# A change to a kernel

A Trainium2 kernel in Tile for eight cores. Each change is traced through the code before it is run; then its result is given, and at the end why.

## The inputs

From the reference program:

~~~python
kernel_name = 'mk_cond_seq_d1_seqx_r4_31f89e'
~~~

The reference program's inputs, by name, type and shape, before any split over the cores:

~~~text
x: bfloat16 [8, 512, 256]
cond_2048: bfloat16 [8, 512]
mask_BxSx1_fk1: bfloat16 [8, 512, 1]
L0_cond_ln_w: bfloat16 [256]
L0_cond_ln_b: bfloat16 [256]
L0_cond_Wq: bfloat16 [256, 256]
L0_cond_bq: bfloat16 [256]
L0_cond_Wk: bfloat16 [256, 256]
L0_cond_bk: bfloat16 [256]
L0_cond_Wv: bfloat16 [256, 256]
L0_cond_bv: bfloat16 [256]
L0_cond_W_emb: bfloat16 [512, 512]
L0_cond_b_emb: bfloat16 [512]
L0_cond_ln2_w: bfloat16 [256]
L0_cond_ln2_b: bfloat16 [256]
L0_cond_W_out: bfloat16 [256, 256]
L0_cond_b_out: bfloat16 [256]
~~~

## The kernel

This version passes the check below.

~~~python
from concourse import mybir, bass
from concourse.replica_groups import get_cc_xor_peer_info
BF = mybir.dt.bfloat16
F32 = mybir.dt.float32
I32 = mybir.dt.int32
ALU = mybir.AluOpType
ACTF = mybir.ActivationFunctionType
AX = mybir.AxisListType
ENG = mybir.EngineType
EPS = 1e-5
def input_shard_spec():
    b = ("core_a", "core_b", "hbm")
    return {
        "x": (b, None, None),
        "cond_2048": (b, None),
        "mask_BxSx1_fk1": (b, None, None),
    }
def accumulate(nc, items, start=True, stop=True):
    for i, (o, l, r) in enumerate(items):
        nc.tensor.matmul(o, l, r, start=start and i == 0, stop=stop and i == len(items) - 1)
def kernel(tc, ins, outs):
    nc = tc.nc
    out = outs[0]
    P = "L0_cond_"
    x = ins["x"]
    V, A, T, G, S = nc.vector, nc.scalar, nc.tensor, nc.gpsimd, nc.sync
    with tc.sbuf_pool(name="sb", bufs=1) as sb, tc.tile_pool(
        name="ps", bufs=2, space=bass.MemoryType.PSUM
    ) as ps:
        def tile(shape, dt, name):
            return sb.tile(shape, dt, name=name)
        def bank(shape, dt, tag, name):
            return ps.tile(shape, dt, tag=tag, name=name)
        recv = [tile([128, 8, 256], BF, f"recv{t}") for t in range(4)]
        ot = [tile([128, 256], BF, f"ot{t}") for t in range(4)]
        with tc.manual_schedule(engines={ENG.PE, ENG.DVE, ENG.Activation, ENG.SP, ENG.Pool}):
            xs = [tile([128, 256], BF, "x0"), tile([128, 256], BF, "x1"), tile([128, 2, 256], BF, "x23")]
            xv = x[0].rearrange("(t p) d -> p t d", p=128)
            S.dma_start(out=xs[0][:], in_=xv[:, 0])
            S.dma_start(out=xs[1][:], in_=xv[:, 1])
            S.dma_start(out=xs[2][:], in_=xv[:, 2:4])
            X = [xs[0][:], xs[1][:], xs[2][:, 0], xs[2][:, 1]]
            vr = tile([16, 128], BF, "vr")
            def rows(t, r0, name, n, eng):
                src = ins[name] if name.startswith(P) else ins[name][0]
                eng.dma_start(out=t[r0 : r0 + n, :], in_=src.rearrange("(c p) -> c p", p=128))
            def wload(name, n=2, w=256):
                t = tile([128, n, w], BF, name)
                S.dma_start(out=t[:], in_=ins[P + name].rearrange("(c p) d -> p c d", p=128))
                return t
            def bload(name):
                t = tile([128, 256], BF, name + "_b")
                S.dma_start(out=t[:], in_=ins[P + name].rearrange("(o d) -> o d", o=1).broadcast_to([128, 256]))
                return t
            wz = tile([128, 256], BF, "wz")
            mb = tile([128, 512], BF, "mb")
            V.memset(wz[:], 0.0)
            V.memset(mb[32:64, :], 1.0)
            V.memset(mb[64:128, :], 1.0)
            S.dma_start(out=mb[0:32, :], in_=ins["mask_BxSx1_fk1"][0].rearrange("t o -> o t").broadcast_to([32, 512]))
            Wk = wload("Wk")
            bvb = bload("bv")
            bqb = bload("bq")
            Wv = wload("Wv")
            Wq = wload("Wq")
            We = wload("W_emb", 4, 512)
            Wo = wload("W_out")
            bob = bload("b_out")
            pid = S.partition_id()
            A.preload_act_table(ACTF.Ln)
            rows(vr, 0, P + "ln_w", 2, G)
            rows(vr, 2, P + "ln_b", 2, G)
            rows(vr, 4, "cond_2048", 4, G)
            ident = tile([128, 128], BF, "ident")
            G.memset(ident[:], 0.0)
            G.affine_select(out=ident[:], in_=ident[:], compare_op=ALU.not_equal, fill=1.0,
                            base=0, pattern=[[-1, 128]], channel_multiplier=1)
            rows(vr, 8, P + "b_emb", 4, G)
            rows(vr, 12, P + "ln2_w", 2, G)
            rows(vr, 14, P + "ln2_b", 2, G)
            row0 = tile([128, 128], BF, "row0")
            V.memset(row0[:], 0.0)
            V.memset(row0[0:1, :], 1.0)
            mrow = tile([128, 128], BF, "mrow")
            V.memset(mrow[:], 0.0)
            V.memset(mrow[0:1, :], 1.0e6)
            V.memset(mrow[32:33, :], -1.0e6)
            epsc = tile([128, 1], F32, "epsc")
            V.memset(epsc[:], EPS)
            vs = tile([128, 4, 2, 128], BF, "vs")
            bmask = tile([128, 128], BF, "bmask")
            G.memset(bmask[:], 0.0)
            for h in range(4):
                G.memset(bmask[32 * h : 32 * h + 32, 32 * h : 32 * h + 32], 1.0)
            att = [tile([128, 132], BF, f"att{c}") for c in range(2)]
            for c in range(2):
                G.memset(att[c][:, 128:132], 0.0)
                for h in range(4):
                    G.memset(att[c][32 * h : 32 * h + 32, 128 + h : 129 + h], 1.0)
            wp = bank([128, 256], F32, "D", "wp")
            for i in range(14):
                T.matmul(wp[:], wz[:, 0:128], wz[:], start=True, stop=True)
            mcp = bank([128, 4], F32, "D", "mcp")
            accumulate(nc, [(mcp[:, t : t + 1], mb[:, 128 * t : 128 * t + 128], row0[:, 0:1]) for t in range(4)])
            mc = tile([128, 4], F32, "mc")
            A.copy(mc[:], mcp[:])
            kT = [bank([128, 512], F32, "A", f"kT{c}") for c in range(2)]
            for c in range(2):
                accumulate(nc, [(kT[c][:], mrow[:], mb[:])], stop=False)
            vp = [bank([128, 2, 256], F32, "C", f"vp{h}") for h in range(2)]
            qp = [bank([128, 2, 256], F32, "B", f"qp{h}") for h in range(2)]
            for p, b in ((vp, bvb), (qp, bqb)):
                for h in range(2):
                    accumulate(nc, [(p[h][:, j], row0[:], b[:]) for j in range(2)], stop=False)
            st = tile([128, 4, 6], F32, "st")
            mv = tile([128, 4, 2], F32, "mv")
            V.bn_stats(st[:, 0], X[0])
            V.bn_stats(st[:, 1], X[1])
            V.bn_aggr(mv[:, 0], st[:, 0])
            V.bn_stats(st[:, 2], X[2])
            V.bn_aggr(mv[:, 1], st[:, 1])
            V.bn_stats(st[:, 3], X[3])
            V.bn_aggr(mv[:, 2], st[:, 2])
            V.bn_aggr(mv[:, 3], st[:, 3])
            lnv = tile([128, 4], F32, "lnv")
            rs = tile([128, 4], F32, "rs")
            A.activation(lnv[:], mv[:, :, 1], ACTF.Ln, bias=epsc[:])
            A.activation(rs[:], lnv[:], ACTF.Exp, scale=-0.5)
            nb = tile([128, 1], F32, "nb")
            xn = [tile([128, 256], BF, f"xn{t}") for t in range(4)]
            V.scalar_tensor_tensor(nb[:], mv[:, 3, 0:1], -1.0, rs[:, 3:4], ALU.mult, ALU.mult)
            for t in range(3):
                V.tensor_scalar(xn[t][:], X[t], mv[:, t, 0:1], rs[:, t : t + 1], ALU.subtract, ALU.mult)
            A.activation(xn[3][:], X[3], ACTF.Identity, bias=nb[:], scale=rs[:, 3:4])
            vcp = bank([128, 16], BF, "D", "vcp")
            T.transpose(vcp[:], vr[:], ident[0:16, 0:16])
            vc = tile([128, 16], F32, "vc")
            V.tensor_copy(vc[:], vcp[:])
            xnT = [tile([128, 2, 256], BF, f"xnT{h}") for h in range(2)]
            for h in range(2):
                p = bank([128, 2, 256], BF, "D", f"xp{h}")
                for t in range(2):
                    for c in range(2):
                        T.transpose(p[:, c, 128 * t : 128 * t + 128], xn[2 * h + t][:, 128 * c : 128 * c + 128], ident[:])
                A.activation(xnT[h][:, 0], p[:, 0], ACTF.Identity, bias=vc[:, 2:3], scale=vc[:, 0:1])
                V.tensor_scalar(xnT[h][:, 1], p[:, 1], vc[:, 1:2], vc[:, 3:4], ALU.mult, ALU.add)
            ce = tile([128, 4], F32, "ce")
            A.activation(ce[:], vc[:, 4:8], ACTF.Exp, scale=-1.0)
            G.tensor_scalar(ce[:], ce[:], 1.0, None, ALU.add)
            def lx(t, f):
                return xnT[t // 2][:, f, 128 * (t % 2) : 128 * (t % 2) + 128]
            nk = tile([128, 2], F32, "nk")
            sk = tile([128, 2], F32, "sk")
            rk = tile([128, 2], F32, "rk")
            ekT = [tile([128, 512], BF, f"ekT{c}") for c in range(2)]
            ek = [tile([128, 4, 128], BF, f"ek{c}") for c in range(2)]
            ekp, eqp = {}, {}
            mq = tile([128, 4, 8], BF, "mq")
            eqn = [tile([128, 256], BF, f"eqn{t}") for t in range(4)]
            eqT = [tile([128, 2, 128], BF, f"eqT{t}") for t in range(4)]
            def kmm(c):
                accumulate(nc, [(kT[c][:, 256 * h : 256 * h + 256], Wk[:, f, 128 * c : 128 * c + 128], xnT[h][:, f])
                                for h in range(2) for f in range(2)], start=False)
            def vmm(h):
                accumulate(nc, [(vp[h][:, j], lx(2 * h + j, f), Wv[:, f]) for j in range(2) for f in range(2)], start=False)
            def qmm(h):
                accumulate(nc, [(qp[h][:, j], lx(2 * h + j, f), Wq[:, f]) for j in range(2) for f in range(2)], start=False)
            def vev(t):
                A.activation(vs[:, t], vp[t // 2][:, t % 2].rearrange("p (c l) -> p c l", c=2), ACTF.Copy, scale=mc[:, t : t + 1])
            def kmax(c):
                V.tensor_reduce(nk[:, c : c + 1], kT[c][:], AX.X, ALU.max, negate=True)
            def kexp(c):
                A.activation(ekT[c][:], kT[c][:], ACTF.Exp, bias=nk[:, c : c + 1], accum_out=sk[:, c : c + 1])
            def ktr(c):
                ekp[c] = bank([128, 4, 128], BF, "D", f"ekp{c}")
                for t in range(4):
                    T.transpose(ekp[c][:, t], ekT[c][:, 128 * t : 128 * t + 128], ident[:])
            def qred(h):
                V.tensor_reduce(mq[:, 2 * h : 2 * h + 2, :].rearrange("p t h -> p (t h)"),
                                qp[h][:].rearrange("p t (h d) -> p (t h) d", d=32), AX.X, ALU.max, negate=True)
            def qsub(h):
                for j in range(2):
                    t = 2 * h + j
                    T.matmul(qp[h][:, j].rearrange("p (h d) -> p h d", d=32), ident[:],
                             mq[:, t, :].unsqueeze(2).to_broadcast([128, 8, 32]), start=False, stop=j == 1, skip_group_check=True)
            def qexp(t):
                A.activation(eqn[t][:], qp[t // 2][:, t % 2], ACTF.Exp)
            def qtr(t):
                eqp[t] = bank([128, 2, 128], BF, "C", f"eqp{t}")
                for c in range(2):
                    T.transpose(eqp[t][:, c], eqn[t][:, 128 * c : 128 * c + 128], ident[:])
            def attmm(c):
                ap = bank([128, 128], F32, "A", f"ap{c}")
                for t in range(4):
                    T.matmul(ap[:], ek[c][:, t], vs[:, t, c], start=t == 0, stop=t == 3)
                return ap
            def attev(c, ap):
                V.scalar_tensor_tensor(att[c][:, 0:128], ap[:], rk[:, c : c + 1], bmask[:], ALU.mult, ALU.mult)
            yps, ys, mvs, r2s, yTs, ops = {}, {}, {}, {}, {}, {}
            def ymm(t):
                yps[t] = bank([128, 2, 132], F32, "A", f"yp{t}")
                accumulate(nc, [(yps[t][:, c], eqT[t][:, c], att[c][:]) for c in range(2)])
            def opre(t):
                ops[t] = bank([128, 256], F32, "B", f"op{t}")
                accumulate(nc, [(ops[t][:], ident[:], X[t]), (ops[t][:], row0[:], bob[:])], stop=False)
            def ystat(t):
                yp = yps[t]
                rq = tile([128, 2, 4], F32, f"rq{t}")
                V.reciprocal(rq[:], yp[:, :, 128:132])
                y = tile([128, 2, 4, 32], BF, f"y{t}")
                V.tensor_tensor(y[:], yp[:, :, 0:128].rearrange("p c (h d) -> p c h d", d=32),
                                rq[:].unsqueeze(3).to_broadcast([128, 2, 4, 32]), ALU.mult)
                ys[t] = y[:].rearrange("p c h d -> p (c h d)")
                yst = tile([128, 6], F32, f"yst{t}")
                mvs[t] = tile([128, 2], F32, f"ymv{t}")
                V.bn_stats(yst[:], ys[t])
                V.bn_aggr(mvs[t][:], yst[:])
            def yrs(t):
                r2s[t] = tile([128, 1], F32, f"yr{t}")
                v, y, s, q = (tile([128, 1], F32, f"{n}{t}") for n in ("nv", "ny", "ns", "nq"))
                V.tensor_scalar(v[:], mvs[t][:, 1:2], EPS, None, ALU.add)
                V.tensor_scalar(y[:].bitcast(I32), v[:].bitcast(I32), -0.5, 1597463007.0, ALU.mult, ALU.add)
                V.tensor_scalar(s[:], v[:], y[:], y[:], ALU.mult, ALU.mult)
                V.tensor_scalar(q[:], s[:], 0.375, -1.25, ALU.mult, ALU.add)
                V.tensor_scalar(q[:], q[:], s[:], 1.875, ALU.mult, ALU.add)
                V.tensor_tensor(r2s[t][:], q[:], y[:], ALU.mult)
            def ynorm(t):
                yn = tile([128, 256], BF, f"yn{t}")
                V.tensor_scalar(yn[:], ys[t], mvs[t][:, 0:1], r2s[t][:], ALU.subtract, ALU.mult)
                yTs[t] = bank([128, 2, 128], BF, "D", f"yT{t}")
                for c in range(2):
                    T.transpose(yTs[t][:, c], yn[:, 128 * c : 128 * c + 128], ident[:])
            def tail(t):
                hT = tile([128, 2, 128], BF, f"hT{t}")
                for c in range(2):
                    A.activation(hT[:, c], yTs[t][:, c], ACTF.Silu, bias=Bb[:, c : c + 1], scale=Aa[:, c : c + 1])
                accumulate(nc, [(ops[t][:], hT[:, c], Wo[:, c]) for c in range(2)], start=False)
                A.copy(ot[t][:], ops[t][:])
            kmm(0)
            kmax(0)
            vmm(0)
            vev(0)
            kmm(1)
            kmax(1)
            vev(1)
            kexp(0)
            qmm(0)
            vmm(1)
            ktr(0)
            qred(0)
            V.tensor_copy(ek[0][:], ekp[0][:])
            vev(2)
            kexp(1)
            qsub(0)
            qmm(1)
            ktr(1)
            vev(3)
            A.copy(ek[1][:], ekp[1][:])
            V.reciprocal(rk[:], sk[:])
            ap0 = attmm(0)
            ap1 = attmm(1)
            attev(0, ap0)
            qexp(0)
            qtr(0)
            A.copy(eqT[0][:], eqp[0][:])
            qexp(1)
            qtr(1)
            attev(1, ap1)
            ymm(0)
            qred(1)
            qsub(1)
            ystat(0)
            A.copy(eqT[1][:], eqp[1][:])
            qexp(2)
            qexp(3)
            A.preload_act_table(ACTF.Silu)
            cr = tile([128, 4], F32, "cr")
            cs = tile([128, 4], BF, "cs")
            em = tile([128, 4], F32, "em")
            e1 = tile([128, 2], F32, "e1")
            Aa = tile([128, 2], F32, "Aa")
            Bb = tile([128, 2], F32, "Bb")
            V.reciprocal(cr[:], ce[:])
            G.tensor_tensor(cs[:], vc[:, 4:8], cr[:], ALU.mult)
            ep = bank([128, 4], F32, "D", "ep")
            accumulate(nc, [(ep[:, j : j + 1], We[:, f, 128 * j : 128 * j + 128], cs[:, f : f + 1])
                            for j in range(4) for f in range(4)])
            V.tensor_tensor(em[:], ep[:], vc[:, 8:12], ALU.add)
            G.tensor_scalar(e1[:], em[:, 0:2], 1.0, None, ALU.add)
            G.tensor_tensor(Aa[:], e1[:], vc[:, 12:14], ALU.mult)
            G.tensor_tensor(Bb[:], e1[:], vc[:, 14:16], ALU.mult)
            G.tensor_tensor(Bb[:], Bb[:], em[:, 2:4], ALU.add)
            ymm(1)
            opre(0)
            yrs(0)
            ynorm(0)
            qtr(2)
            A.copy(eqT[2][:], eqp[2][:])
            ystat(1)
            tail(0)
            ymm(2)
            opre(1)
            yrs(1)
            ynorm(1)
            qtr(3)
            A.copy(eqT[3][:], eqp[3][:])
            ystat(2)
            tail(1)
            ymm(3)
            opre(2)
            yrs(2)
            ynorm(2)
            ystat(3)
            tail(2)
            opre(3)
            yrs(3)
            ynorm(3)
            tail(3)
        with tc.collective(
            replica_groups=[list(range(8))], shared_outs=[r[:] for r in recv], sems=4
        ) as cc:
            for arm in tc.SwitchCoreId([mybir.EngineType.Pool], n=128):
                rank = arm.logical % 8
                if rank == 0:
                    cc.wait_entry_barrier(synchronizes=[r[:] for r in recv])
                    tot = 0
                    for r in range(1, 8):
                        info = get_cc_xor_peer_info(arm.logical, r, node_id_4=arm.node_id_4)
                        tot += bin(info.peer_dma_mask).count("1")
                    for t in range(4):
                        cc.wait_inc(cc.sems[t], tot, acquire=[recv[t][:]])
                else:
                    info = get_cc_xor_peer_info(arm.logical, rank, node_id_4=arm.node_id_4)
                    for t in range(4):
                        cc.remote_dma(recv[t][:, rank, :], ot[t][:], remote_sem=cc.sems[t], pid=info.peer_pid,
                                      routing_id=info.peer_routing_id, dma_engine_mask=info.peer_dma_mask)
        with tc.If(pid == 0):
            for t in range(4):
                ov = out[:, 128 * t : 128 * t + 128, :].rearrange("b p d -> p b d")
                S.dma_start(out=ov[:, 0], in_=ot[t][:])
                S.dma_start(out=ov[:, 1:8], in_=recv[t][:, 1:8])
~~~

## The check

Each version is built for the chip and then run in the instruction-level simulator with its race detector on. The run must end, and the outputs must be finite and agree with the reference within bounds. A version can fail by a data race, a semaphore race, a deadlock, NaN or inf, wrong values, a read of memory that it has not written, or a refusal by the build. The simulator fills memory that was never written with NaN and refuses most reads of bytes that still belong to an earlier tile. Tile gives a tile its slot at its first write; tiles of one tag take their slots in the order in which the code first writes them, while other ready work may be reordered; a deadlock over slots is found when the kernel is built.

## Change 1, to the kernel above

~~~diff
--- before.py
+++ after.py
@@ -15,9 +15,25 @@
         "cond_2048": (b, None),
         "mask_BxSx1_fk1": (b, None, None),
     }
-def accumulate(nc, items, start=True, stop=True):
+def accumulate(nc, items, start=True, stop=True, reopen=False):
     for i, (o, l, r) in enumerate(items):
-        nc.tensor.matmul(o, l, r, start=start and i == 0, stop=stop and i == len(items) - 1)
+        nc.tensor.matmul(o, l, r, start=start and i == 0, stop=stop and i == len(items) - 1, skip_group_check=reopen)
+ORDER = """
+st_.V.0 st_.V.1 ag.V.0 ag.V.1 st_.V.2 ln.A.0 mcp.P st_.V.3 kmask.P.0 ex.A.0 mc_.A ag.V.2 ag.V.3 kmask.P.1
+xn_.V.1 ln.A.1 xn_.V.0 xT.P.1 ex.A.1 vcp.P xn_.V.3 xT.P.0 vb.P.1 vc_.A xn_.V.2 xev.A.0.0 xT.P.3 xev.V.0.1
+xT.P.2 vb.P.0 ce_.A xev.A.1.0 xev.V.1.1 kmm.P.1.0 G_.G.0 vmm.P.0 vmm.P.1 cr_.V kmm.P.1.1 G_.G.1 vev.A.1 qb.P.0
+kmax.V.1 kmm.P.0.0 vev.A.0 kmm.P.0.1 qmm.P.0 kmax.V.0 qmm.P.1 kexp.A.1 vmm.P.2 vmm.P.3 qred.V.1 qb.P.1
+kexp.A.0 qred.V.0 ktr.P.1 qmm.P.2 vev.V.2 ekev.A.1 ktr.P.0 vev.V.3 qmm.P.3 ekev.A.0 qsub.P.0 qsub.P.1 qred.V.3
+attmm.P.1 qexp.A.0 qred.V.2 attmm.P.0 qexp.A.1 arec.V.1 qtr.P.0 vcp2.P arec.V.0 aev.V.1 qtr.P.1 eqev.A.0
+qsub.P.2 aev.V.0 qsub.P.3 eqev.A.1 vc2_.V qexp.A.3 ymm.P.0 ymm.P.1 qexp.A.2 yrec.V.0 qtr.P.3 yrec.V.1 ep.P
+ymul.V.0 eqev.A.3 ymul.V.1 opre.P.0 ysq.A.0 em_.V qtr.P.2 yu.V.0 ymean.V.0 ymm.P.3 ysq.A.1 yu.V.1 G_.G.2
+opre.P.3 c.V.0.0 ymean.V.1 c.V.0.1 load.A yrec.V.3 opre.P.1 c.V.0.2 c.V.0.3 c.V.1.0 c.V.0.4 c.V.1.1 yn_.V.0
+c.V.1.2 yTr.P.0 eqev.A.2 c.V.1.3 ymul.V.3 sil.A.0.0 c.V.1.4 ymm.P.2 opre.P.2 yn_.V.1 sil.A.0.1 yu.V.3 om.P.0.0
+yrec.V.2 ysq.A.3 ymean.V.3 om.P.0.1 ymul.V.2 yTr.P.1 oev.A.0 c.V.3.0 yu.V.2 c.V.3.1 sil.A.1.0 c.V.3.2
+sil.A.1.1 c.V.3.3 ymean.V.2 om.P.1.0 c.V.3.4 ysq.A.2 yn_.V.3 om.P.1.1 yTr.P.3 oev.A.1 c.V.2.0 c.V.2.1
+sil.A.3.0 c.V.2.2 c.V.2.3 sil.A.3.1 c.V.2.4 om.P.3.0 yn_.V.2 om.P.3.1 yTr.P.2 oev.A.3 sil.A.2.0 sil.A.2.1
+om.P.2.0 om.P.2.1 oev.A.2
+"""
 def kernel(tc, ins, outs):
     nc = tc.nc
     out = outs[0]
@@ -25,12 +41,15 @@
     x = ins["x"]
     V, A, T, G, S = nc.vector, nc.scalar, nc.tensor, nc.gpsimd, nc.sync
     with tc.sbuf_pool(name="sb", bufs=1) as sb, tc.tile_pool(
-        name="ps", bufs=2, space=bass.MemoryType.PSUM
+        name="ps", bufs=1, space=bass.MemoryType.PSUM
     ) as ps:
         def tile(shape, dt, name):
             return sb.tile(shape, dt, name=name)
-        def bank(shape, dt, tag, name):
-            return ps.tile(shape, dt, tag=tag, name=name)
+        tiles = {}
+        def bank(name, b, shape, dt=F32):
+            if name not in tiles:
+                tiles[name] = ps.tile(shape, dt, tag=f"b{b}", name=name)
+            return tiles[name]
         recv = [tile([128, 8, 256], BF, f"recv{t}") for t in range(4)]
         ot = [tile([128, 256], BF, f"ot{t}") for t in range(4)]
         with tc.manual_schedule(engines={ENG.PE, ENG.DVE, ENG.Activation, ENG.SP, ENG.Pool}):
@@ -40,7 +59,8 @@
             S.dma_start(out=xs[1][:], in_=xv[:, 1])
             S.dma_start(out=xs[2][:], in_=xv[:, 2:4])
             X = [xs[0][:], xs[1][:], xs[2][:, 0], xs[2][:, 1]]
-            vr = tile([16, 128], BF, "vr")
+            vr = tile([8, 128], BF, "vr")
+            vr2 = tile([8, 128], BF, "vr2")
             def rows(t, r0, name, n, eng):
                 src = ins[name] if name.startswith(P) else ins[name][0]
                 eng.dma_start(out=t[r0 : r0 + n, :], in_=src.rearrange("(c p) -> c p", p=128))
@@ -67,7 +87,7 @@
             Wo = wload("W_out")
             bob = bload("b_out")
             pid = S.partition_id()
-            A.preload_act_table(ACTF.Ln)
+            A.preload_act_table_set("natural_log_exp_and_others")
             rows(vr, 0, P + "ln_w", 2, G)
             rows(vr, 2, P + "ln_b", 2, G)
             rows(vr, 4, "cond_2048", 4, G)
@@ -75,9 +95,9 @@
             G.memset(ident[:], 0.0)
             G.affine_select(out=ident[:], in_=ident[:], compare_op=ALU.not_equal, fill=1.0,
                             base=0, pattern=[[-1, 128]], channel_multiplier=1)
-            rows(vr, 8, P + "b_emb", 4, G)
-            rows(vr, 12, P + "ln2_w", 2, G)
-            rows(vr, 14, P + "ln2_b", 2, G)
+            rows(vr2, 0, P + "b_emb", 4, G)
+            rows(vr2, 4, P + "ln2_w", 2, G)
+            rows(vr2, 6, P + "ln2_b", 2, G)
             row0 = tile([128, 128], BF, "row0")
             V.memset(row0[:], 0.0)
             V.memset(row0[0:1, :], 1.0)
@@ -87,7 +107,8 @@
             V.memset(mrow[32:33, :], -1.0e6)
             epsc = tile([128, 1], F32, "epsc")
             V.memset(epsc[:], EPS)
-            vs = tile([128, 4, 2, 128], BF, "vs")
+            vs = tile([128, 4, 2, 130], BF, "vs")
+            V.memset(vs[:, :, :, 128:130], 1.0)
             bmask = tile([128, 128], BF, "bmask")
             G.memset(bmask[:], 0.0)
             for h in range(4):
@@ -97,225 +118,258 @@
                 G.memset(att[c][:, 128:132], 0.0)
                 for h in range(4):
                     G.memset(att[c][32 * h : 32 * h + 32, 128 + h : 129 + h], 1.0)
-            wp = bank([128, 256], F32, "D", "wp")
+            wp = bank("wp", 6, [128, 256])
             for i in range(14):
                 T.matmul(wp[:], wz[:, 0:128], wz[:], start=True, stop=True)
-            mcp = bank([128, 4], F32, "D", "mcp")
-            accumulate(nc, [(mcp[:, t : t + 1], mb[:, 128 * t : 128 * t + 128], row0[:, 0:1]) for t in range(4)])
             mc = tile([128, 4], F32, "mc")
-            A.copy(mc[:], mcp[:])
-            kT = [bank([128, 512], F32, "A", f"kT{c}") for c in range(2)]
-            for c in range(2):
-                accumulate(nc, [(kT[c][:], mrow[:], mb[:])], stop=False)
-            vp = [bank([128, 2, 256], F32, "C", f"vp{h}") for h in range(2)]
-            qp = [bank([128, 2, 256], F32, "B", f"qp{h}") for h in range(2)]
-            for p, b in ((vp, bvb), (qp, bqb)):
-                for h in range(2):
-                    accumulate(nc, [(p[h][:, j], row0[:], b[:]) for j in range(2)], stop=False)
-            st = tile([128, 4, 6], F32, "st")
-            mv = tile([128, 4, 2], F32, "mv")
-            V.bn_stats(st[:, 0], X[0])
-            V.bn_stats(st[:, 1], X[1])
-            V.bn_aggr(mv[:, 0], st[:, 0])
-            V.bn_stats(st[:, 2], X[2])
-            V.bn_aggr(mv[:, 1], st[:, 1])
-            V.bn_stats(st[:, 3], X[3])
-            V.bn_aggr(mv[:, 2], st[:, 2])
-            V.bn_aggr(mv[:, 3], st[:, 3])
-            lnv = tile([128, 4], F32, "lnv")
-            rs = tile([128, 4], F32, "rs")
-            A.activation(lnv[:], mv[:, :, 1], ACTF.Ln, bias=epsc[:])
-            A.activation(rs[:], lnv[:], ACTF.Exp, scale=-0.5)
-            nb = tile([128, 1], F32, "nb")
+            st = [tile([128, 6], F32, f"st{t}") for t in range(4)]
+            mv = [tile([128, 2, 2], F32, f"mv{h}") for h in range(2)]
+            lnv = [tile([128, 2], F32, f"lnv{h}") for h in range(2)]
+            rs = [tile([128, 2], F32, f"rs{h}") for h in range(2)]
             xn = [tile([128, 256], BF, f"xn{t}") for t in range(4)]
-            V.scalar_tensor_tensor(nb[:], mv[:, 3, 0:1], -1.0, rs[:, 3:4], ALU.mult, ALU.mult)
-            for t in range(3):
-                V.tensor_scalar(xn[t][:], X[t], mv[:, t, 0:1], rs[:, t : t + 1], ALU.subtract, ALU.mult)
-            A.activation(xn[3][:], X[3], ACTF.Identity, bias=nb[:], scale=rs[:, 3:4])
-            vcp = bank([128, 16], BF, "D", "vcp")
-            T.transpose(vcp[:], vr[:], ident[0:16, 0:16])
-            vc = tile([128, 16], F32, "vc")
-            V.tensor_copy(vc[:], vcp[:])
-            xnT = [tile([128, 2, 256], BF, f"xnT{h}") for h in range(2)]
-            for h in range(2):
-                p = bank([128, 2, 256], BF, "D", f"xp{h}")
-                for t in range(2):
-                    for c in range(2):
-                        T.transpose(p[:, c, 128 * t : 128 * t + 128], xn[2 * h + t][:, 128 * c : 128 * c + 128], ident[:])
-                A.activation(xnT[h][:, 0], p[:, 0], ACTF.Identity, bias=vc[:, 2:3], scale=vc[:, 0:1])
-                V.tensor_scalar(xnT[h][:, 1], p[:, 1], vc[:, 1:2], vc[:, 3:4], ALU.mult, ALU.add)
+            vc = tile([128, 8], F32, "vc")
+            xnT = [[tile([128, 256], BF, f"xnT{h}{c}") for c in range(2)] for h in range(2)]
             ce = tile([128, 4], F32, "ce")
-            A.activation(ce[:], vc[:, 4:8], ACTF.Exp, scale=-1.0)
-            G.tensor_scalar(ce[:], ce[:], 1.0, None, ALU.add)
-            def lx(t, f):
-                return xnT[t // 2][:, f, 128 * (t % 2) : 128 * (t % 2) + 128]
-            nk = tile([128, 2], F32, "nk")
-            sk = tile([128, 2], F32, "sk")
-            rk = tile([128, 2], F32, "rk")
-            ekT = [tile([128, 512], BF, f"ekT{c}") for c in range(2)]
-            ek = [tile([128, 4, 128], BF, f"ek{c}") for c in range(2)]
-            ekp, eqp = {}, {}
-            mq = tile([128, 4, 8], BF, "mq")
-            eqn = [tile([128, 256], BF, f"eqn{t}") for t in range(4)]
-            eqT = [tile([128, 2, 128], BF, f"eqT{t}") for t in range(4)]
-            def kmm(c):
-                accumulate(nc, [(kT[c][:, 256 * h : 256 * h + 256], Wk[:, f, 128 * c : 128 * c + 128], xnT[h][:, f])
-                                for h in range(2) for f in range(2)], start=False)
-            def vmm(h):
-                accumulate(nc, [(vp[h][:, j], lx(2 * h + j, f), Wv[:, f]) for j in range(2) for f in range(2)], start=False)
-            def qmm(h):
-                accumulate(nc, [(qp[h][:, j], lx(2 * h + j, f), Wq[:, f]) for j in range(2) for f in range(2)], start=False)
-            def vev(t):
-                A.activation(vs[:, t], vp[t // 2][:, t % 2].rearrange("p (c l) -> p c l", c=2), ACTF.Copy, scale=mc[:, t : t + 1])
-            def kmax(c):
-                V.tensor_reduce(nk[:, c : c + 1], kT[c][:], AX.X, ALU.max, negate=True)
-            def kexp(c):
-                A.activation(ekT[c][:], kT[c][:], ACTF.Exp, bias=nk[:, c : c + 1], accum_out=sk[:, c : c + 1])
-            def ktr(c):
-                ekp[c] = bank([128, 4, 128], BF, "D", f"ekp{c}")
-                for t in range(4):
-                    T.transpose(ekp[c][:, t], ekT[c][:, 128 * t : 128 * t + 128], ident[:])
-            def qred(h):
-                V.tensor_reduce(mq[:, 2 * h : 2 * h + 2, :].rearrange("p t h -> p (t h)"),
-                                qp[h][:].rearrange("p t (h d) -> p (t h) d", d=32), AX.X, ALU.max, negate=True)
-            def qsub(h):
-                for j in range(2):
-                    t = 2 * h + j
-                    T.matmul(qp[h][:, j].rearrange("p (h d) -> p h d", d=32), ident[:],
-                             mq[:, t, :].unsqueeze(2).to_broadcast([128, 8, 32]), start=False, stop=j == 1, skip_group_check=True)
-            def qexp(t):
-                A.activation(eqn[t][:], qp[t // 2][:, t % 2], ACTF.Exp)
-            def qtr(t):
-                eqp[t] = bank([128, 2, 128], BF, "C", f"eqp{t}")
-                for c in range(2):
-                    T.transpose(eqp[t][:, c], eqn[t][:, 128 * c : 128 * c + 128], ident[:])
-            def attmm(c):
-                ap = bank([128, 128], F32, "A", f"ap{c}")
-                for t in range(4):
-                    T.matmul(ap[:], ek[c][:, t], vs[:, t, c], start=t == 0, stop=t == 3)
-                return ap
-            def attev(c, ap):
-                V.scalar_tensor_tensor(att[c][:, 0:128], ap[:], rk[:, c : c + 1], bmask[:], ALU.mult, ALU.mult)
-            yps, ys, mvs, r2s, yTs, ops = {}, {}, {}, {}, {}, {}
-            def ymm(t):
-                yps[t] = bank([128, 2, 132], F32, "A", f"yp{t}")
-                accumulate(nc, [(yps[t][:, c], eqT[t][:, c], att[c][:]) for c in range(2)])
-            def opre(t):
-                ops[t] = bank([128, 256], F32, "B", f"op{t}")
-                accumulate(nc, [(ops[t][:], ident[:], X[t]), (ops[t][:], row0[:], bob[:])], stop=False)
-            def ystat(t):
-                yp = yps[t]
-                rq = tile([128, 2, 4], F32, f"rq{t}")
-                V.reciprocal(rq[:], yp[:, :, 128:132])
-                y = tile([128, 2, 4, 32], BF, f"y{t}")
-                V.tensor_tensor(y[:], yp[:, :, 0:128].rearrange("p c (h d) -> p c h d", d=32),
-                                rq[:].unsqueeze(3).to_broadcast([128, 2, 4, 32]), ALU.mult)
-                ys[t] = y[:].rearrange("p c h d -> p (c h d)")
-                yst = tile([128, 6], F32, f"yst{t}")
-                mvs[t] = tile([128, 2], F32, f"ymv{t}")
-                V.bn_stats(yst[:], ys[t])
-                V.bn_aggr(mvs[t][:], yst[:])
-            def yrs(t):
-                r2s[t] = tile([128, 1], F32, f"yr{t}")
-                v, y, s, q = (tile([128, 1], F32, f"{n}{t}") for n in ("nv", "ny", "ns", "nq"))
-                V.tensor_scalar(v[:], mvs[t][:, 1:2], EPS, None, ALU.add)
-                V.tensor_scalar(y[:].bitcast(I32), v[:].bitcast(I32), -0.5, 1597463007.0, ALU.mult, ALU.add)
-                V.tensor_scalar(s[:], v[:], y[:], y[:], ALU.mult, ALU.mult)
-                V.tensor_scalar(q[:], s[:], 0.375, -1.25, ALU.mult, ALU.add)
-                V.tensor_scalar(q[:], q[:], s[:], 1.875, ALU.mult, ALU.add)
-                V.tensor_tensor(r2s[t][:], q[:], y[:], ALU.mult)
-            def ynorm(t):
-                yn = tile([128, 256], BF, f"yn{t}")
-                V.tensor_scalar(yn[:], ys[t], mvs[t][:, 0:1], r2s[t][:], ALU.subtract, ALU.mult)
-                yTs[t] = bank([128, 2, 128], BF, "D", f"yT{t}")
-                for c in range(2):
-                    T.transpose(yTs[t][:, c], yn[:, 128 * c : 128 * c + 128], ident[:])
-            def tail(t):
-                hT = tile([128, 2, 128], BF, f"hT{t}")
-                for c in range(2):
-                    A.activation(hT[:, c], yTs[t][:, c], ACTF.Silu, bias=Bb[:, c : c + 1], scale=Aa[:, c : c + 1])
-                accumulate(nc, [(ops[t][:], hT[:, c], Wo[:, c]) for c in range(2)], start=False)
-                A.copy(ot[t][:], ops[t][:])
-            kmm(0)
-            kmax(0)
-            vmm(0)
-            vev(0)
-            kmm(1)
-            kmax(1)
-            vev(1)
-            kexp(0)
-            qmm(0)
-            vmm(1)
-            ktr(0)
-            qred(0)
-            V.tensor_copy(ek[0][:], ekp[0][:])
-            vev(2)
-            kexp(1)
-            qsub(0)
-            qmm(1)
-            ktr(1)
-            vev(3)
-            A.copy(ek[1][:], ekp[1][:])
-            V.reciprocal(rk[:], sk[:])
-            ap0 = attmm(0)
-            ap1 = attmm(1)
-            attev(0, ap0)
-            qexp(0)
-            qtr(0)
-            A.copy(eqT[0][:], eqp[0][:])
-            qexp(1)
-            qtr(1)
-            attev(1, ap1)
-            ymm(0)
-            qred(1)
-            qsub(1)
-            ystat(0)
-            A.copy(eqT[1][:], eqp[1][:])
-            qexp(2)
-            qexp(3)
-            A.preload_act_table(ACTF.Silu)
             cr = tile([128, 4], F32, "cr")
             cs = tile([128, 4], BF, "cs")
             em = tile([128, 4], F32, "em")
             e1 = tile([128, 2], F32, "e1")
             Aa = tile([128, 2], F32, "Aa")
             Bb = tile([128, 2], F32, "Bb")
-            V.reciprocal(cr[:], ce[:])
-            G.tensor_tensor(cs[:], vc[:, 4:8], cr[:], ALU.mult)
-            ep = bank([128, 4], F32, "D", "ep")
-            accumulate(nc, [(ep[:, j : j + 1], We[:, f, 128 * j : 128 * j + 128], cs[:, f : f + 1])
-                            for j in range(4) for f in range(4)])
-            V.tensor_tensor(em[:], ep[:], vc[:, 8:12], ALU.add)
-            G.tensor_scalar(e1[:], em[:, 0:2], 1.0, None, ALU.add)
-            G.tensor_tensor(Aa[:], e1[:], vc[:, 12:14], ALU.mult)
-            G.tensor_tensor(Bb[:], e1[:], vc[:, 14:16], ALU.mult)
-            G.tensor_tensor(Bb[:], Bb[:], em[:, 2:4], ALU.add)
-            ymm(1)
-            opre(0)
-            yrs(0)
-            ynorm(0)
-            qtr(2)
-            A.copy(eqT[2][:], eqp[2][:])
-            ystat(1)
-            tail(0)
-            ymm(2)
-            opre(1)
-            yrs(1)
-            ynorm(1)
-            qtr(3)
-            A.copy(eqT[3][:], eqp[3][:])
-            ystat(2)
-            tail(1)
-            ymm(3)
-            opre(2)
-            yrs(2)
-            ynorm(2)
-            ystat(3)
-            tail(2)
-            opre(3)
-            yrs(3)
-            ynorm(3)
-            tail(3)
+            vc2 = tile([128, 8], F32, "vc2")
+            nk = [tile([128, 1], F32, f"nk{c}") for c in range(2)]
+            rk = [tile([128, 1], F32, f"rk{c}") for c in range(2)]
+            ekT = [tile([128, 512], BF, f"ekT{c}") for c in range(2)]
+            ek = [tile([128, 4, 128], BF, f"ek{c}") for c in range(2)]
+            mq = [tile([128, 8], BF, f"mq{t}") for t in range(4)]
+            eqn = [tile([128, 256], BF, f"eqn{t}") for t in range(4)]
+            eqT = [tile([128, 2, 128], BF, f"eqT{t}") for t in range(4)]
+            rq = [tile([128, 2, 4], F32, f"rq{t}") for t in range(4)]
+            y = [tile([128, 2, 4, 32], BF, f"y{t}") for t in range(4)]
+            sqj = [tile([128, 256], BF, f"sqj{t}") for t in range(4)]
+            sy, my, uy, ssq, cv, cy, cq, cw, r2 = ([tile([128, 1], F32, f"{n}{t}") for t in range(4)]
+                                                   for n in ("sy", "my", "uy", "ssq", "cv", "cy", "cq", "cw", "r2"))
+            yn = [tile([128, 256], BF, f"yn{t}") for t in range(4)]
+            hT = [tile([128, 2, 128], BF, f"hT{t}") for t in range(4)]
+            def kT(c):
+                return bank(f"kT{c}", c, [128, 512])
+            def xp(h, c):
+                return bank(f"xp{h}{c}", 2 + h if c else 6 + h, [128, 256], BF)
+            def vp(h):
+                return bank(f"vp{h}", 4 + h, [128, 2, 256])
+            def qp(h):
+                return bank(f"qp{h}", 2 + h, [128, 2, 256])
+            def ekp(c):
+                return bank(f"ekp{c}", 6 + c, [128, 4, 128], BF)
+            def eqp(t):
+                return bank(f"eqp{t}", 4 + t % 2, [128, 2, 128], BF)
+            def ap(c):
+                return bank(f"ap{c}", c, [128, 129])
+            def yp(t):
+                return bank(f"yp{t}", t % 2, [128, 2, 132])
+            def yT(t):
+                return bank(f"yT{t}", 6 + t % 2, [128, 2, 128], BF)
+            def opt(t):
+                return bank(f"op{t}", (2, 3, 4, 5)[t], [128, 256])
+            def lx(t, f):
+                return xnT[t // 2][f][:, 128 * (t % 2) : 128 * (t % 2) + 128]
+            def yf(t):
+                return y[t][:].rearrange("p c h d -> p (c h d)")
+            S2 = {}
+            def step(f):
+                S2[f.__name__] = f
+            @step
+            def st_(e, t):
+                V.bn_stats(st[t][:], X[t])
+            @step
+            def ag(e, t):
+                V.bn_aggr(mv[t // 2][:, t % 2], st[t][:])
+            @step
+            def ln(e, h):
+                A.activation(lnv[h][:], mv[h][:, :, 1], ACTF.Ln, bias=epsc[:])
+            @step
+            def ex(e, h):
+                A.activation(rs[h][:], lnv[h][:], ACTF.Exp, scale=-0.5)
+            @step
+            def xn_(e, t):
+                V.tensor_scalar(xn[t][:], X[t], mv[t // 2][:, t % 2, 0:1], rs[t // 2][:, t % 2 : t % 2 + 1], ALU.subtract, ALU.mult)
+            @step
+            def mcp(e):
+                p = bank("mcp", 6, [128, 4])
+                accumulate(nc, [(p[:, t : t + 1], mb[:, 128 * t : 128 * t + 128], row0[:, 0:1]) for t in range(4)])
+            @step
+            def mc_(e):
+                A.copy(mc[:], tiles["mcp"][:])
+            @step
+            def kmask(e, c):
+                accumulate(nc, [(kT(c)[:], mrow[:], mb[:])], stop=False)
+            @step
+            def vcp(e):
+                T.transpose(bank("vcp", 7, [128, 8], BF)[:], vr[:], ident[0:8, 0:8])
+            @step
+            def vc_(e):
+                (A.copy if e == "A" else V.tensor_copy)(vc[:], tiles["vcp"][:])
+            @step
+            def xT(e, t):
+                for c in range(2):
+                    T.transpose(xp(t // 2, c)[:, 128 * (t % 2) : 128 * (t % 2) + 128], xn[t][:, 128 * c : 128 * c + 128], ident[:])
+            @step
+            def xev(e, h, c):
+                if e == "A":
+                    A.activation(xnT[h][c][:], xp(h, c)[:], ACTF.Identity, bias=vc[:, 2 + c : 3 + c], scale=vc[:, c : c + 1])
+                else:
+                    V.tensor_scalar(xnT[h][c][:], xp(h, c)[:], vc[:, c : c + 1], vc[:, 2 + c : 3 + c], ALU.mult, ALU.add)
+            @step
+            def vb(e, h):
+                accumulate(nc, [(vp(h)[:, j], row0[:], bvb[:]) for j in range(2)], stop=False)
+            @step
+            def qb(e, h):
+                accumulate(nc, [(qp(h)[:, j], row0[:], bqb[:]) for j in range(2)], stop=False)
+            @step
+            def kmm(e, c, h):
+                accumulate(nc, [(kT(c)[:, 256 * h : 256 * h + 256], Wk[:, f, 128 * c : 128 * c + 128], xnT[h][f][:])
+                                for f in range(2)], start=False, stop=h == 1)
+            @step
+            def vmm(e, t):
+                accumulate(nc, [(vp(t // 2)[:, t % 2], lx(t, f), Wv[:, f]) for f in range(2)], start=False, stop=t % 2 == 1)
+            @step
+            def qmm(e, t):
+                accumulate(nc, [(qp(t // 2)[:, t % 2], lx(t, f), Wq[:, f]) for f in range(2)], start=False, stop=t % 2 == 1)
+            @step
+            def vev(e, t):
+                o, i = vs[:, t, :, 0:128], vp(t // 2)[:, t % 2].rearrange("p (c l) -> p c l", c=2)
+                if e == "A":
+                    A.activation(o, i, ACTF.Copy, scale=mc[:, t : t + 1])
+                else:
+                    V.tensor_scalar(o, i, mc[:, t : t + 1], None, ALU.mult)
+            @step
+            def kmax(e, c):
+                V.tensor_reduce(nk[c][:], kT(c)[:], AX.X, ALU.max, negate=True)
+            @step
+            def kexp(e, c):
+                A.activation(ekT[c][:], kT(c)[:], ACTF.Exp, bias=nk[c][:])
+            @step
+            def ktr(e, c):
+                for t in range(4):
+                    T.transpose(ekp(c)[:, t], ekT[c][:, 128 * t : 128 * t + 128], ident[:])
+            @step
+            def ekev(e, c):
+                (A.copy if e == "A" else V.tensor_copy)(ek[c][:], ekp(c)[:])
+            @step
+            def attmm(e, c):
+                for t in range(4):
+                    T.matmul(ap(c)[:], ek[c][:, t], vs[:, t, c, 0:129], start=t == 0, stop=t == 3)
+            @step
+            def arec(e, c):
+                V.reciprocal(rk[c][:], ap(c)[:, 128:129])
+            @step
+            def aev(e, c):
+                V.scalar_tensor_tensor(att[c][:, 0:128], ap(c)[:, 0:128], rk[c][:], bmask[:], ALU.mult, ALU.mult)
+            @step
+            def qred(e, t):
+                V.tensor_reduce(mq[t][:], qp(t // 2)[:, t % 2].rearrange("p (h d) -> p h d", d=32), AX.X, ALU.max, negate=True)
+            @step
+            def qsub(e, t):
+                T.matmul(qp(t // 2)[:, t % 2].rearrange("p (h d) -> p h d", d=32), ident[:],
+                         mq[t][:].unsqueeze(2).to_broadcast([128, 8, 32]), start=False, stop=True, skip_group_check=True)
+            @step
+            def qexp(e, t):
+                A.activation(eqn[t][:], qp(t // 2)[:, t % 2], ACTF.Exp)
+            @step
+            def qtr(e, t):
+                for c in range(2):
+                    T.transpose(eqp(t)[:, c], eqn[t][:, 128 * c : 128 * c + 128], ident[:])
+            @step
+            def eqev(e, t):
+                (A.copy if e == "A" else V.tensor_copy)(eqT[t][:], eqp(t)[:])
+            @step
+            def ymm(e, t):
+                accumulate(nc, [(yp(t)[:, c], eqT[t][:, c], att[c][:]) for c in range(2)])
+            @step
+            def yrec(e, t):
+                V.reciprocal(rq[t][:], yp(t)[:, :, 128:132])
+            @step
+            def ymul(e, t):
+                V.scalar_tensor_tensor(y[t][:], yp(t)[:, :, 0:128].rearrange("p c (h d) -> p c h d", d=32), 1.0,
+                                       rq[t][:].unsqueeze(3).to_broadcast([128, 2, 4, 32]), ALU.mult, ALU.mult, accum_out=sy[t][:])
+            @step
+            def ysq(e, t):
+                A.activation(sqj[t][:], yf(t), ACTF.Square, scale=1.0 / 16, accum_out=ssq[t][:])
+            @step
+            def ymean(e, t):
+                V.tensor_scalar(my[t][:], sy[t][:], 1.0 / 256, None, ALU.mult)
+            @step
+            def yu(e, t):
+                V.scalar_tensor_tensor(uy[t][:], sy[t][:], 1.0 / 65536, sy[t][:], ALU.mult, ALU.mult)
+            @step
+            def c(e, t, i):
+                if i == 0:
+                    V.scalar_tensor_tensor(cv[t][:], ssq[t][:], EPS, uy[t][:], ALU.add, ALU.subtract)
+                elif i == 1:
+                    V.tensor_scalar(cy[t][:].bitcast(I32), cv[t][:].bitcast(I32), -0.5, 1597463007.0, ALU.mult, ALU.add)
+                elif i == 2:
+                    V.scalar_tensor_tensor(cq[t][:], cv[t][:], cy[t][:], cy[t][:], ALU.mult, ALU.mult)
+                elif i == 3:
+                    V.scalar_tensor_tensor(cw[t][:], cq[t][:], -10.0 / 3, cq[t][:], ALU.add, ALU.mult)
+                else:
+                    V.scalar_tensor_tensor(r2[t][:], cw[t][:], 5.0, cy[t][:], ALU.add, ALU.mult)
+            @step
+            def yn_(e, t):
+                V.tensor_scalar(yn[t][:], yf(t), my[t][:], r2[t][:], ALU.subtract, ALU.mult)
+            @step
+            def yTr(e, t):
+                for c in range(2):
+                    T.transpose(yT(t)[:, c], yn[t][:, 128 * c : 128 * c + 128], ident[:])
+            @step
+            def opre(e, t):
+                accumulate(nc, [(opt(t)[:], ident[:], X[t]), (opt(t)[:], row0[:], bob[:])], stop=False)
+            @step
+            def sil(e, t, c):
+                A.activation(hT[t][:, c], yT(t)[:, c], ACTF.Silu, bias=Bb[:, c : c + 1], scale=Aa[:, c : c + 1])
+            @step
+            def om(e, t, c):
+                accumulate(nc, [(opt(t)[:], hT[t][:, c], Wo[:, c])], start=False, stop=c == 1)
+            @step
+            def oev(e, t):
+                (A.copy if e == "A" else V.tensor_copy)(ot[t][:], opt(t)[:])
+            @step
+            def load(e):
+                A.preload_act_table(ACTF.Silu)
+            @step
+            def ce_(e):
+                A.activation(ce[:], vc[:, 4:8], ACTF.Exp, scale=-1.0)
+            @step
+            def cr_(e):
+                V.reciprocal(cr[:], ce[:])
+            @step
+            def vcp2(e):
+                T.transpose(bank("vcp2", 6, [128, 8], BF)[:], vr2[:], ident[0:8, 0:8])
+            @step
+            def vc2_(e):
+                V.tensor_copy(vc2[:], tiles["vcp2"][:])
+            @step
+            def ep(e):
+                p = bank("ep", 7, [128, 4])
+                accumulate(nc, [(p[:, j : j + 1], We[:, f, 128 * j : 128 * j + 128], cs[:, f : f + 1])
+                                for j in range(4) for f in range(4)])
+            @step
+            def em_(e):
+                V.tensor_tensor(em[:], tiles["ep"][:], vc2[:, 0:4], ALU.add)
+            @step
+            def G_(e, i):
+                if i == 0:
+                    G.tensor_scalar(ce[:], ce[:], 1.0, None, ALU.add)
+                elif i == 1:
+                    G.tensor_tensor(cs[:], vc[:, 4:8], cr[:], ALU.mult)
+                else:
+                    G.tensor_scalar(e1[:], em[:, 0:2], 1.0, None, ALU.add)
+                    G.tensor_tensor(Aa[:], e1[:], vc2[:, 4:6], ALU.mult)
+                    G.tensor_scalar(Aa[:], Aa[:], 0.375, None, ALU.mult)
+                    G.tensor_tensor(Bb[:], e1[:], vc2[:, 6:8], ALU.mult)
+                    G.tensor_tensor(Bb[:], Bb[:], em[:, 2:4], ALU.add)
+            for item in ORDER.split():
+                nm, eng, *args = item.split(".")
+                S2[nm](eng, *map(int, args))
         with tc.collective(
             replica_groups=[list(range(8))], shared_outs=[r[:] for r in recv], sems=4
         ) as cc:
@@ -327,15 +381,15 @@
                     for r in range(1, 8):
                         info = get_cc_xor_peer_info(arm.logical, r, node_id_4=arm.node_id_4)
                         tot += bin(info.peer_dma_mask).count("1")
-                    for t in range(4):
+                    for t in (0, 1, 3, 2):
                         cc.wait_inc(cc.sems[t], tot, acquire=[recv[t][:]])
                 else:
                     info = get_cc_xor_peer_info(arm.logical, rank, node_id_4=arm.node_id_4)
-                    for t in range(4):
+                    for t in (0, 1, 3, 2):
                         cc.remote_dma(recv[t][:, rank, :], ot[t][:], remote_sem=cc.sems[t], pid=info.peer_pid,
                                       routing_id=info.peer_routing_id, dma_engine_mask=info.peer_dma_mask)
         with tc.If(pid == 0):
-            for t in range(4):
+            for t in (0, 1, 3, 2):
                 ov = out[:, 128 * t : 128 * t + 128, :].rearrange("b p d -> p b d")
                 S.dma_start(out=ov[:, 0], in_=ot[t][:])
                 S.dma_start(out=ov[:, 1:8], in_=recv[t][:, 1:8])
~~~

### Trace

1. Inventory of the diff, in order.
- `accumulate` gains `reopen=False`, passed as `skip_group_check`.
- `ORDER` is a new string; the end of the section runs `S2[nm](eng, *map(int, args))` over it.
- The PSUM pool goes to `bufs=1`; `bank(name, b, ...)` caches a tile under tag `b0`..`b7`.
- `vr` shrinks to 8 rows and `vr2` takes the other 8; `vc`/`vc2` follow.
- The activation preload names a set.
- `vs` becomes `[128,4,2,130]`, with ones at 128:130; `sk` goes.
- All compute is recast as steps; the y statistics move to `accum_out` sums.
- `Aa` gains a factor 0.375.
- The collective and output loops run 0, 1, 3, 2.

2. Eight tags of one slot make eight banks, the whole PSUM (8 × 2 KiB per partition, by the Trainium skill's page on PSUM). The largest tile is `[128,512]` fp32 = 2048 bytes, one bank. Nothing overflows.

3. Is any tile touched after its bank's successor is first written in the order? That could be a cycle. Bank by bank:
- b0: kT0 is last read by `kexp.A.0`; `attmm.P.0` writes ap0, last read by `aev.V.0`; `ymm.P.0` follows; `ymul.V.0` ends yp0 before `ymm.P.2`.
- b1: `kexp.A.1`, `attmm.P.1`, `aev.V.1`, `ymm.P.1`, `ymul.V.1`, then `ymm.P.3`.
- b2: xp01 ends at `xev.V.0.1`, then `qb.P.0`; qp0 ends at `qexp.A.1`, then `opre.P.0`.
- b3: xp11 ends at `xev.V.1.1`, then `qb.P.1`; qp1 ends at `qexp.A.2`, then `opre.P.1`.
- b4: vp0 ends at `vev.A.0`; `qtr.P.0`, `eqev.A.0`, `qtr.P.2`, `eqev.A.2`, then `opre.P.2`.
- b5: vp1 ends at `vev.V.3`; `qtr.P.1`, `eqev.A.1`, `qtr.P.3`, `eqev.A.3`, then `opre.P.3`.
- b6: wp, `mcp.P`/`mc_.A`, xp00 from `xT.P.1` to `xev.A.0.0`, `ktr.P.0`/`ekev.A.0`, `vcp2.P`/`vc2_.V`, `yTr.P.0`/`sil.A.0.1`, `yTr.P.2`.
- b7: `vcp.P`/`vc_.A`, xp10 from `xT.P.3` to `xev.A.1.0`, `ktr.P.1`/`ekev.A.1`, `ep.P`/`em_.V`, `yTr.P.1`/`sil.A.1.1`, `yTr.P.3`.
Every old tile's last reader precedes the next tile's first write, so waits point backward in one total order and no cycle exists.

4. Is anything read before it is written? First trips: `ln.A.0` follows `ag.V.0` and `ag.V.1`, and `xn_.V.1` follows `ex.A.0`. `xev.A.0.0` needs both `xT.P.1` and `xT.P.0` plus `vc_.A`; all precede it. `xn_.V.3` follows `ex.A.1`. Middle: `cr_.V` follows `G_.G.0`, `G_.G.1` follows `cr_.V`, `attmm.P.1` follows vev 1, 0, 2, 3 and `ekev.A.1`; `ymm.P.0` follows both aev steps and `eqev.A.0`. Each `qsub` follows its `qred`. `em_.V` follows `vc2_.V` and `ep.P`. Last: token tile 2 runs `ymul.V.2`, `yu.V.2`, `ymean.V.2`, `ysq.A.2`, c.2.0–4, `yn_.V.2`, `yTr.P.2`, `sil.A.2.0/1`, `om.P.2.0/1`, `oev.A.2`. Tiles 0, 1 and 3 have five c steps each as well. `G_.G.2` precedes `sil.A.0.0`. All writers come first.

5. Could Python names collide? `step` returns nothing, so `c`, `ep` and `vcp` become None in `kernel`; later uses go through `S2` by name. Functions needing `c` take a parameter or loop their own. The helper `ap(c)` is not a step. Tensors `st`, `ce`, `vc`, `em` keep their names because their steps end in an underscore. The tuple unpack has nine names and nine strings. `tiles["mcp"]`, `tiles["vcp"]`, `tiles["vcp2"]` and `tiles["ep"]` are made before use.

6. Are accumulation flags intact? The Trainium skill's page on PSUM says `first_mm` clears the whole bank's bits in the written quadrants, and matmuls without it overwrite clear elements. `vb` starts on j=0 only; j=1 overwrites, and vmm 0, 1 then add, stopping at t=1. The order has vmm 0, 1, 2, 3 and qmm 0, 1, 2, 3, so the stop is last. `kmm` goes h=0 then h=1 for both c. `om` goes c=0 then 1. Between `opre` and `om` no other tile enters that bank. `ep`'s 16 matmuls start once, each column overwriting first. `qsub` adds onto set bits with `skip_group_check=True`, as each element was already written. No start clears a live group.

7. Operand rules. GpSimd operands in the `G_` steps are `ce`, `cs`, `vc`, `cr`, `em`, `e1`, `Aa`, `Bb`, `vc2`: all SBUF. VectorE instructions have at most one PSUM tensor: `aev` takes ap with bmask, `ymul` takes yp with rq, `em_` takes ep with vc2. `xev` and `vev` take one PSUM input. VectorE and ScalarE write only SBUF. `vcp` transposes `[8,128]` with `ident[0:8,0:8]` to `[128,8]`, a match, with bf16 out of bf16.

8. `ymul` is the most unusual form: a scalar_tensor_tensor with three free dims and `accum_out`. In yp, (h d) merges to 2×128; rq merges to 8×32 with step 0; y is contiguous 256. The element counts agree at 256. What operation the accumulator uses is not printed; the Trainium skill only says such an op is a main instruction plus an accumulator read. `ymean` requires a sum. This stays an open risk, not a finding.

9. Arithmetic. `ssq` = Σ(y/16)² = Σy²/256. `uy` = sy²/65536, the squared mean. `cv` = ssq + EPS − uy. With s = cv·cy², the last steps give (s² − 10s/3 + 5)·cy; times 0.375 this is 0.375s² − 1.25s + 1.875, the former polynomial, and 0.375 is put into `Aa`, which multiplies only the normalised part. `Bb` uses unscaled `e1`. Averages over features have a mean small beside their spread, so fp32 subtraction is mild.

10. The key sum. Formerly `sk` was ScalarE's sum over 512 tokens. Now column 128 of `vs`, memset to 1.0 and never touched by `vev` (it writes 0:128), gives Σ ek through four matmuls over the same bf16 ek as the numerator. Masked tokens have ek = 0, so the denominator agrees. Slice 0:129 stays in the 130 row.

11. Rows: vr holds ln_w 0–1, ln_b 2–3, cond 4–7; `xev` reads `c` and `2+c`, `ce_` reads 4:8. vr2 holds b_emb 0–3, ln2_w 4–5, ln2_b 6–7; `em_` and `G_` read exactly those.

12. Tables: all Exp steps precede `load.A`. `ysq.A.3` and `ysq.A.2` use Square afterwards. By the skill's ScalarE page the compiler places a load wherever one is needed, so at worst this costs time. Whether the builder accepts the preload by set name is not shown; the name itself is a shipped set.

13. Collective: sender and waiter keep `cc.sems[t]` with `recv[t]`, each semaphore used for one t, with `tot` unchanged. Permuting 2 and 3 on both sides changes no count. The output loop covers all four t once.

14. Weighing: slot reuse, definition order, group flags and algebra all close. The riskiest new access is `ymul` with `accum_out=sy[t][:]`, whose fp32 destination is written before `yu` and `ymean` read it; only its unseen accumulator rule and the named preload remain open. A pass is forecast; a build refusal or wrong values from that sum would be the next candidates.

Verdict before the run: it passes the check (chance of passing: 80 in 100).

### Result

The version passed the check.

## Why change 1 passed

A near version deadlocked:

~~~text
concourse.bass_interp.DeadlockException: Deadlock detected!
Tile vcp_330 (needed by I-331, InstMatmult from kernel.py::208) is waiting for a slot of tag 'b7' of pool 'ps' (bufs=1); all of that tag's slots are held by xp00_325.
If the tiles on a line above must be live at the same time, raise bufs= for their tag or give some of them another tag.
Core 0, ins I-333, InstMatmult from kernel.py::215 deadlocked waiting for instruction I-331, InstMatmult from kernel.py::208 to start in instruction I-333
Core 0, ins I-334, InstMatmult from kernel.py::215 deadlocked waiting for instruction I-333, InstMatmult from kernel.py::215 to start in instruction I-334
[cut]
~~~

From that version to this one:

~~~diff
--- before.py
+++ after.py
@@ -155,5 +155,5 @@
                 return bank(f"kT{c}", c, [128, 512])
             def xp(h, c):
-                return bank(f"xp{h}{c}", 2 + h if c else 6 + (1 - h), [128, 256], BF)
+                return bank(f"xp{h}{c}", 2 + h if c else 6 + h, [128, 256], BF)
             def vp(h):
                 return bank(f"vp{h}", 4 + h, [128, 2, 256])
~~~

The likeliest break was the sharing of single-slot tags. `bufs=1` gives each `b{b}` one tile at a time, so every old tile's last reader must be able to run before the next tile's first write, without needing anything queued behind that write.

The tight spot is banks 6 and 7 around the input transposes. `ORDER` has `xT.P.1`, then `vcp.P`, then `xT.P.0`, then `vc_.A`, then `xev.A.0.0`. With `6 + h`, xp00 takes b6, whose `mcp` was finished by `mc_.A`. `vcp` takes b7, freed by `vc_.A`, and `xT.P.3` puts xp10 there afterwards.

In the near version `6 + (1 - h)` put xp00 in b7. `xT.P.1` wrote it first, so `vcp` waited for xp00's slot. xp00 is last read by `xev.A.0.0`, which needs `xT.P.0` and `vc` from `vc_.A`. Both lie behind `vcp.P`: `xT.P.0` on the tensor queue, `vc_.A` by data. The message says so: `vcp_330` waits for b7, held by `xp00_325`, and later matmul instructions wait on I-331.

The rule, one slot per tag held until the old tile's last access, comes from the code and the message. Tile found the cycle while building, so nothing would reach a chip.

The trace in hindsight. The forecast was right. Step 3 decided it: its b6 line, "xp00 from `xT.P.1` to `xev.A.0.0`", and its b7 line, "`vcp.P`/`vc_.A`, xp10 from `xT.P.3`", are exactly what the near version breaks.

Step 8's "three free dims" is right: `y` is `[128, 2, 4, 32]`, and 2×4×32 = 256 agrees with the other operands.

The result settles the doubts left open in steps 8 and 12: the accumulator of `ymul` sums, within the check's bounds, and the builder accepts the named preload. Both had rested on behaviour not printed. It says nothing about the chip for either.

To carry over. When a pool drops to one slot per tag, list each tag's tiles in issue order and check that nothing the old tile's last reader needs, by data or by queue order, is issued at or after the next tile's first write.
